# A change to a kernel

A Trainium2 kernel in raw Bass. Each change is traced through the code before it is run; then its result is given, and at the end why.

## The inputs

From the reference program:

~~~python
kernel_name = 'mk_adj_ffn_d1_adj_r2_ca9358'
_drawn_inputs = setup_inputs
def setup_inputs(seed: int=0):
    np.random.seed(seed)
    _w = jnp.asarray
    def _rec_inputs():
        import jax
        import jax.numpy as jnp
        _gk = jax.random.key(seed)
        x = -0.0002928 + 1 * jax.random.normal(jax.random.fold_in(_gk, 1), (64, 128, 128), jnp.float32)
        _w = (1.0 + jnp.arange(128, dtype=jnp.float32)) ** (-0.5)
        _w = _w / _w.mean()
        _pij = jnp.clip(0.015625 * _w[:, None] * _w[None, :], 0.0, 1.0)
        _a = jax.random.uniform(jax.random.fold_in(_gk, 2), (64, 128, 128)) < _pij
        _af = _a.astype(jnp.float32)
        adj = _af
        return (x, adj)
    x, adj = _rec_inputs()
    def _L0_gnn_setup():
        import jax, jax.numpy as jnp
        import numpy as np
        ALPHA = 0.2
        NEG = -9000000000000000.0
        key = jax.random.key(seed)
        k1, k2, k3, k4 = jax.random.split(key, 4)
        B, N, F_in, F_out = (8, 1024, 128, 128)
        x = jax.random.normal(k1, (B, N, F_in), dtype=jnp.float32)
        adj = (jax.random.uniform(k2, (B, N, N)) < 0.05).astype(jnp.float32)
        W = jax.random.normal(k3, (F_in, F_out), jnp.float32) * (1.414 * np.sqrt(2.0 / (F_in + F_out)))
        a = jax.random.normal(k4, (2 * F_out, 1), jnp.float32) * (1.414 * np.sqrt(2.0 / (2 * F_out + 1)))
        return {'input': x, 'adj': adj, 'W': W, 'a': a}
    _L0_gnn_all = _L0_gnn_setup()
    _L0_gnn_in = {k: v for k, v in _L0_gnn_all.items() if k in ('W', 'a')}
    del _L0_gnn_all
    def _L0_ffn_setup():
        import jax, jax.numpy as jnp
        import numpy as np
        TOP_K = 2
        key = jax.random.key(seed)
        ks = jax.random.split(key, 4)
        B, L, D, H, E = (8, 2048, 128, 512, 8)
        s = 0.02
        return {'x': jax.random.normal(ks[0], (B, L, D), jnp.float32), 'Wg': jax.random.normal(ks[1], (D, E), jnp.float32) * s, 'bg': jnp.zeros((E,), jnp.float32), 'W1': jax.random.normal(ks[2], (E, D, H), jnp.float32) * s, 'b1': jnp.zeros((E, H), jnp.float32), 'W2': jax.random.normal(ks[3], (E, H, D), jnp.float32) * s, 'b2': jnp.zeros((E, D), jnp.float32)}
    _L0_ffn_all = _L0_ffn_setup()
    _L0_ffn_in = {k: v for k, v in _L0_ffn_all.items() if k in ('Wg', 'bg', 'W1', 'b1', 'W2', 'b2')}
    del _L0_ffn_all
    return {'x': x, 'adj': adj, 'L0_gnn_W': _L0_gnn_in['W'], 'L0_gnn_a': _L0_gnn_in['a'], 'L0_ffn_Wg': _L0_ffn_in['Wg'], 'L0_ffn_bg': _L0_ffn_in['bg'], 'L0_ffn_W1': _L0_ffn_in['W1'], 'L0_ffn_b1': _L0_ffn_in['b1'], 'L0_ffn_W2': _L0_ffn_in['W2'], 'L0_ffn_b2': _L0_ffn_in['b2']}
def setup_inputs(seed=0):
    import zlib
    import numpy as np
    out = dict(_drawn_inputs(seed))
    spreads = {'L0_ffn_bg': (0.0, 0.1), 'L0_ffn_b1': (0.0, 0.595), 'L0_ffn_b2': (0.0, 0.1)}
    factors = {}
    for name, (base, spread) in spreads.items():
        noise = np.random.default_rng([zlib.crc32(name.encode()), seed]).standard_normal(out[name].shape)
        drawn = base * np.exp(spread * noise) if base else spread * noise
        out[name] = jnp.asarray(drawn.astype(out[name].dtype))
    for name, factor in factors.items():
        out[name] = (out[name] * factor).astype(out[name].dtype)
    return out
~~~

## The kernel

This version passes the check below. Parts that the changes do not touch are left out, as marked.

~~~python
from contextlib import ExitStack
import concourse.bass as bass
from concourse import mybir
ALU = mybir.AluOpType
ACT = mybir.ActivationFunctionType
AX = mybir.AxisListType
F32 = mybir.dt.float32
F32R = mybir.dt.float32r
I32 = mybir.dt.int32
BF16 = mybir.dt.bfloat16
P = 128
ALPHA = 0.2
NEG = -9000000000000000.0
EPS = 1e-5
LOW = -3.0e38
def gat_moe(nc, x, adj, W, a, Wg, bg, W1, b1, W2, b2, out):
    B, N, D = x.shape
    E, _, H = W1.shape
    T = B * N
    G = 4
    NB = B // G
    C = H // P
    K = 2
    TILES = 4
    QUAD = TILES * P
    HALF = QUAD // 2
    REGION = T + QUAD
    SPARE = E - 1
    def sure(batches):
        return -(-(K * batches * G * N - E * (QUAD - 1)) // QUAD)
    EARLY = [6, 8, 10, 12, 14, NB]
    FULL = sure(NB)
    HALVES = FULL - (-(K * T - E * (HALF - 1)) // HALF) - FULL * QUAD // HALF
    NQ = HALVES + (K * T - FULL * QUAD - (HALVES - FULL) * HALF) // P + E - 1
    PHASES = [(b, 0 if k == 0 else sure(EARLY[k - 1]), sure(b)) for k, b in enumerate(EARLY)] + [(NB, FULL, HALVES), (NB, HALVES, NQ)]
    def tiles(unit):
        return TILES if unit < FULL else TILES // 2 if unit < HALVES else 1
    def rows_of(unit):
        return tiles(unit) * P
    ZONE = 13
    STEPS = NB + 5
    LOADED = [(0, 1)] + [(q, min(q + 4, NQ)) for q in range(1, NQ, 4)]
    ROW = D + 2
    TOKEN, SECOND = D, D + 1
    assert N == P and D == P and NB % 2 == 0 and H % P == 0 and E * C + E <= P
    x_dram = x.rearrange("(b g) n d -> b n g d", g=G)
    adj_dram = adj.rearrange("(b g) n d -> b n g d", g=G)
    out_dram = out.rearrange("(b g) n d -> b n g d", g=G)
    with ExitStack() as ctx:
        def sb(name, shape, dt=F32):
            return ctx.enter_context(nc.sbuf_tensor(name, shape, dt))
        def sem(name):
            return ctx.enter_context(nc.semaphore(name))
        rows_dram = nc.dram_tensor("rows_dram", (E * REGION + SPARE * QUAD, ROW), F32, kind="Internal").ap()
        w_dram = nc.dram_tensor("w_dram", (E, P, 2, H), F32, kind="Internal").ap()
        y_dram = nc.dram_tensor("y_dram", (K * T + (E + E) * QUAD, D), F32, kind="Internal").ap()
        y_load = y_dram[0:K * T, :].rearrange("(b n r) d -> b n (r d)", n=N, r=G * K)
        bank = [ctx.enter_context(nc.psum_tensor(f"bank{i}", [P, 512], F32)) for i in range(8)]
# ... lines 59 to 65 left out
        a_sum = sb("a_sum", [D, 1])
        w_gate = sb("w_gate", [P, E])
        b_gate = sb("b_gate", [P, E])
        WS = 3
        w1_now = sb("w1_now", [P, WS, 2, H], F32R)
        W2S = 6
        w2_now = sb("w2_now", [P, W2S, H])
        b_rows = sb("b_rows", [E * C + E, P])
        b1_cols = sb("b1_cols", [P, E, C])
        b2_cols = sb("b2_cols", [P, E])
        x_all = sb("x_all", [P, B, D])
        MASKS = 3
        mask = sb("mask", [P, MASKS, G, N])
        centre = sb("centre", [P, P])
        w_centred = sb("w_centred", [P, D + 1])
        RING = 3
        adj_ring = sb("adj_ring", [P, RING, G, N])
        xT_here = sb("xT_here", [P, G, N])
        filler = sb("filler", [P, 512], BF16)
        h_sb = sb("h_sb", [P, 2, G, D + 1])
        attT = sb("attT", [P, G, N])
        att = sb("att", [P, G, N])
        exp_u = sb("exp_u", [P, G, D])
        xe = sb("xe", [P, G, D])
        xn2T = sb("xn2T", [P, G, N])
        act_h = sb("act_h", [P, 2, C, QUAD])
        WR = 2
        YS = 8
        y_sb = sb("y_sb", [P, YS, TILES, D])
        w_raw = y_sb[:].rearrange("p y t d -> p (y t d)")[:, 0:WR * H].rearrange("p (r h) -> p r h", r=WR)
        w_parts = y_sb[:].rearrange("p y t d -> p (y t d)")[:, WR * H:3 * WR * H].rearrange("p (r k h) -> p r k h", r=WR, k=2).bitcast(F32R)
# ... lines 97 to 99 left out
        WT = 6
# ... lines 101 to 118 left out
        SLOTS = 6
        pay = sb("pay", [P, SLOTS, G, ROW])
        logits = sb("logits", [P, B, E])
        MOST = 2 * G
# ... lines 123 to 126 left out
        key = sb("key", [P, K, MOST])
# ... lines 128 to 138 left out
        token = sb("token", [P, B])
# ... lines 140 to 144 left out
        AHEAD = 4
        y_in = y_buf[:, 0:AHEAD * G * K * D].rearrange("p (a g k d) -> p a g k d", a=AHEAD, g=G, k=K)
        NR = max(end - start for _, start, end in PHASES)
        quad_i = sb("quad_i", [P, NR], I32)
        quad = sb("quad", [P, NR])
# ... lines 150 to 160 left out
        LOADS = 4
        xg = sb("xg", [P, LOADS, TILES, ROW])
        DESTS = 16
        dest = sb("dest", [P, DESTS, TILES], I32)
        yT = sb("yT", [P, 2, QUAD])
        XS = 8
# ... lines 167 to 191 left out
        logit_done, logit_copied = sem("logit_done"), sem("logit_copied")
        route, scanned, seated, seats_read, placed = sem("route"), sem("scanned"), sem("seated"), sem("seats_read"), sem("placed")
        sent = [sem(f"sent{i}") for i in range(SLOTS)]
        experts_known = sem("experts_known")
        gap_exp, gates_made = sem("gap_exp"), sem("gates_made")
        xg_in = [sem(f"xg_in{i}") for i in range(LOADS)]
        dest_made = sem("dest_made")
        gT_done, gT_high, gT_low = sem("gT_done"), sem("gT_high"), sem("gT_low")
        pre_done, gelu_done, out_done = sem("pre_done"), sem("gelu_done"), sem("out_done")
        yT_copied, y_done, y_copied = sem("yT_copied"), sem("y_done"), sem("y_copied")
        scattered = [sem(f"scattered{i}") for i in range(YS)]
        y_rows_in = [sem(f"y_rows_in{i}") for i in range(AHEAD)]
        y1_gated, first_added, both_added = sem("y1_gated"), sem("first_added"), sem("both_added")
        out_sent = [sem(f"out_sent{i}") for i in range(AHEAD)]
        HEAD, SOFT = 3, 10
        ALONE = 6
        GROUPS = [(j, j + 1) for j in range(ALONE)] + [(j, j + 2) for j in range(ALONE, NB - 2, 2)] + [(NB - 2, NB - 1), (NB - 1, NB)]
        def wait(eng, semaphore, value):
            if value > 0:
                eng.wait_ge(semaphore, value)
        def flat(ap):
            return ap.rearrange("p g d -> p (g d)")
        def some(t, j):
            return t[:, j * G:(j + 1) * G, :]
        def norms(t):
            lo = 0 if 0 <= t < NB else 1
            hi = 2 if 0 <= t - 3 < NB else 1
            return (lo, hi) if lo < hi else None
        def pair(k):
            return [e for e in (2 * k, 2 * k + 1) if 0 <= e < E]
        def group_ending(j):
            return next((n for n, (_, end) in enumerate(GROUPS) if end == j + 1), None)
        def used(slot):
            return len(range(slot, NB, SLOTS))
        def iterations(t):
            return [2 * (t - ZONE), 2 * (t - ZONE) + 1] if t >= ZONE else []
        AFTER = 2 * (STEPS - ZONE)
        def u_bank(j):
            return 1
        def landed(q):
            return 16 * sum(tiles(k) for k in range(q % YS, q + 1, YS)) if q >= 0 else 0
        def out_bank(q):
            return 0 if q >= FULL and q % 2 else 7
        def phase_of(quad):
            return next(k for k, (_, _, end) in enumerate(PHASES) if quad < end)
        def phase_after(n):
            return next((k for k, (batches, _, _) in enumerate(PHASES) if batches == GROUPS[n][1]), None)
        def load_of(quad):
            return next((k for k, (start, _) in enumerate(LOADED) if start == quad), None)
        def register_of(quad):
            return 0 if quad == 0 else 1 + (quad - 1) // 4 % 2 * 4 + (quad - 1) % 4
        def column(t, reg, c):
            return t[:, bass.ds(reg, 1), c:c + 1].rearrange("p o c -> p (o c)")
        block = ctx.enter_context(nc.Block())
        @block.sync
        def _(sp):
            sp.dma_start(w_gat, W).then_inc(const_in, 16)
            for t in range(2):
                sp.dma_start(a_both[:, t:t + 1], a[t * D:(t + 1) * D, :]).then_inc(const_in, 16)
            sp.dma_start(w_gate[:], Wg).then_inc(const_in, 16)
            sp.dma_start(b_gate[:], bg.partition_broadcast(P)).then_inc(const_in, 16)
            for t in range(NB):
                wait(sp, mv_made, t - XS + 1)
                sp.dma_start(some(x_all, t), x_dram[t]).then_inc(x_in[t % XS], 16)
                wait(sp, mask_made, t - RING + 1)
                sp.dma_start(adj_ring[:, t % RING], adj_dram[t]).then_inc(adj_in[t % RING], 16)
                for e in pair(t - 2):
                    wait(sp, w_low, e - WR + 1)
                    sp.dma_start(w_raw[:, e % WR], W1[e]).then_inc(w_in[e % WR], 16)
                for e in pair(t - 3):
                    sp.wait_ge(w_low, e + 1)
                    sp.dma_start(w_dram[e], w_parts[:, e % WR].bitcast(F32)).then_inc(w_out[e % WR], 16)
                if t == 0:
                    sp.dma_start(b_rows[0:E * C, :], b1.rearrange("e (c p) -> (e c) p", p=P)).then_inc(bias_in, 16)
                    sp.dma_start(b_rows[E * C:E * C + E, :], b2).then_inc(bias_in, 16)
                if t == 2:
                    sp.wait_ge(pad_step, 3)
                    sp.dma_start(rows_dram[E * REGION:E * REGION + SPARE * QUAD, :].rearrange("(e p t) c -> p e (t c)", p=P, t=TILES),
                                 pad[:, 0:SPARE].rearrange("p e t c -> p e (t c)")).then_inc(spare_out, 16)
            start_at = [sp.alloc_register(f"row_at{i}") for i in range(9)]
            of_expert = [sp.alloc_register(f"weights_of{i}") for i in range(9)]
            for r in range(WR):
                sp.wait_ge(w_out[r], 16 * E // WR)
            for i in range(NQ):
                phase = phase_of(i)
                batches, first_quad, _ = PHASES[phase]
                if i == FULL - 1:
                    sp.wait_ge(pad_made, 1)
                    sp.wait_ge(experts_known, len(PHASES))
                    pad_at = [sp.alloc_register(f"pad_at{e}") for e in range(E)]
                    sp.load(pad_at[0:E], pad_row[0:1, 0:E])
                    for e in range(E):
                        at_row = sp.snap(pad_at[e], min_val=0, max_val=E * REGION - QUAD)
                        sp.dma_start(rows_dram[bass.ds(at_row, QUAD), :].rearrange("(p t) c -> p (t c)", t=TILES),
                                     pad[:, e].rearrange("p t c -> p (t c)")).then_inc(pads_out, 16)
                if i == first_quad:
                    sp.wait_ge(experts_known, phase + 1)
                    for s in range(SLOTS):
                        sp.wait_ge(sent[s], 16 * K * G * len(range(s, batches, SLOTS)))
                    if i == FULL:
                        sp.wait_ge(pads_out, 16 * E)
                        sp.wait_ge(spare_out, 16)
                if load_of(i) is not None:
                    start, end = LOADED[load_of(i)]
                    sp.load(start_at[register_of(start):register_of(end - 1) + 1], start_i[0:1, start:end])
                    sp.load(of_expert[register_of(start):register_of(end - 1) + 1], expert_i[0:1, start:end])
                s = i % LOADS
                wait(sp, gT_done, i - LOADS + 1)
                wait(sp, dest_made, i - LOADS + 1)
                at_row = sp.snap(start_at[register_of(i)], min_val=0, max_val=E * REGION + (SPARE - 1) * QUAD)
                sp.dma_start(xg[:, s, 0:tiles(i)].rearrange("p t c -> p (t c)"),
                             rows_dram[bass.ds(at_row, rows_of(i)), :].rearrange("(p t) c -> p (t c)", t=tiles(i))).then_inc(xg_in[s], 16)
                whose = sp.snap(of_expert[register_of(i)], min_val=0, max_val=E - 1)
                if i < FULL:
                    wait(sp, pre_done, (i - WS + 1) * C)
                    sp.dma_start(w1_now[:, i % WS].rearrange("p k h -> p (k h)").bitcast(F32),
                                 w_dram[bass.ds(whose, 1)].rearrange("o p k h -> (o p) (k h)")).then_inc(w1_here[i % WS], 16)
                else:
                    wait(sp, pre_done, (i - WT + 1) * C if i - WT >= FULL else 0)
                    sp.dma_start(w1_small[:, (i - FULL) % WT],
                                 W1[bass.ds(whose, 1)].rearrange("o p h -> (o p) h")).then_inc(small_here[(i - FULL) % WT], 16)
# ... lines 313 to 315 left out
            for s in range(YS):
                sp.wait_ge(scattered[s], landed(max(q for q in range(NQ) if q % YS == s)))
            def fetch(j):
                sp.dma_start(y_in[:, j % AHEAD].rearrange("p g k d -> p (g k d)"), y_load[j]).then_inc(y_rows_in[j % AHEAD], 16)
# ... lines 320 to 330 left out
        def _(pool):
# ... lines 332 to 351 left out
            pool.memset(reset[:, :, 0:1], 0.0)
            for dst, src in ((rev[:], rev_i[:]), (base[:], base_i[:]), (at[:], base_i[:]), (token[:], token_i[:]), (quad[:], quad_i[:])):
                last = pool.tensor_copy(dst, src)
            last.then_inc(tables_made, 1)
            pool.memset(y_buf[:], 0.0).then_inc(pad_step, 1)
            pool.wait_ge(pad_step, 1)
            pool.memset(pad[:, :, :, SECOND:SECOND + 1].rearrange("p e t c -> p e (t c)"), -1.0)
            pool.tensor_copy(pad[:, :, :, TOKEN], pad_i[:]).then_inc(pad_step, 1)
            pool.wait_ge(pad_step, 2)
            pool.tensor_copy(pad_i[:], pad[:, :, :, TOKEN]).then_inc(pad_step, 1)
            pool.wait_ge(tables_made, 1)
            def scatter_out(q):
                pool.wait_ge(dest_made, q + 1)
                pool.wait_ge(y_copied, q + 1)
                for t in range(tiles(q)):
                    pool.indirect_dma_start(
                        y_dram, bass.IndirectOffsetOnAxis(ap=dest[:, q % DESTS, t:t + 1], axis=0),
                        y_sb[:, q % YS, t, :], None).then_inc(scattered[q % YS], 16)
            def rows_before(t):
                if t < ZONE or t == STEPS - 2:
                    return 0
                return iterations(t)[0] - 1 if t < STEPS - 2 else iterations(t)[0] - 3
            out_next = 0
            for t in range(STEPS):
                for e in pair(t - 2):
                    pool.wait_ge(w_high, e + 1)
                    pool.tensor_tensor(w_parts[:, e % WR, 1], w_raw[:, e % WR], w_parts[:, e % WR, 0].bitcast(F32), ALU.subtract
                                       ).then_inc(w_low, 1)
                if t == 3:
                    pool.wait_ge(spare_out, 16)
                    pool.tensor_scalar(pad[:, :, :, TOKEN], pad[:, :, :, TOKEN], float(E * QUAD), None, ALU.add
                                       ).then_inc(pad_made, 1)
                n = group_ending(t - 5)
                if n is not None:
                    for q in range(out_next, rows_before(t)):
                        scatter_out(q)
                    out_next = max(out_next, rows_before(t))
                    start, end = GROUPS[n]
                    pool.wait_ge(placed, n + 1)
                    pool.wait_ge(normed2, end)
                    for j in range(start, end):
                        for g in range(G):
                            for k in range(K):
                                pool.indirect_dma_start(
                                    rows_dram, bass.IndirectOffsetOnAxis(ap=row_i[:, k, j * G + g:j * G + g + 1], axis=0),
                                    pay[:, j % SLOTS, g, :], None).then_inc(sent[j % SLOTS], 16)
            for q in range(out_next, NQ):
                scatter_out(q)
            for j in range(NB):
# ... lines 401 to 404 left out
        def _(act):
# ... lines 406 to 416 left out
            def exps(t):
                def has(k):
                    return 0 <= t - k < NB
                if norms(t - 1):
                    lo, hi = norms(t - 1)
                    s = (t - 1) % 2
                    wait(act, mv_made, min(t, NB))
                    wait(act, mv2_made, min(t - 3, NB))
                    act.activation(log_var[:, lo:hi], mv[:, s, lo:hi, :, 1], ACT.Ln, bias=eps[:]).then_inc(log_made, 1)
                    act.wait_ge(log_made, t)
                    act.activation(guess[:, lo:hi], log_var[:, lo:hi], ACT.Exp, scale=-0.5).then_inc(guess_made, 1)
                if has(2):
                    j = t - 2
# ... lines 430 to 437 left out
            def copy_xT(j):
                if 0 <= j < NB:
                    act.wait_ge(xT_done, j + 1)
                    wait(act, h_done, j)
                    act.activation(flat(xT_here), bank[0][:], ACT.Copy).then_inc(xT_copied, 1)
            def normalise2(j):
                if 0 <= j < NB:
                    act.wait_ge(back_made, j + 4)
                    wait(act, sent[j % SLOTS], 16 * K * G * (j // SLOTS))
                    for g in range(G):
                        last = act.activation(pay[:, j % SLOTS, g, 0:D], x_all[:, j * G + g, :], ACT.Identity,
                                              bias=back[:, (j + 3) % 2, 1, g:g + 1], scale=rstd[:, (j + 3) % 2, 1, g:g + 1])
                    last.then_inc(normed2, 1)
            def copy_aT(j):
                if 0 <= j < NB:
                    act.wait_ge(aT_done, j + 1)
                    wait(act, u_done, j)
                    act.activation(flat(attT), bank[3 if j + 2 < ZONE else 0][:], ACT.Copy).then_inc(aT_copied, 1)
            def copy_h(j):
                if 0 <= j < NB:
                    act.wait_ge(h_done, j + 1)
                    wait(act, u_done, j - 1)
                    wait(act, soft_step, (j - 2) * SOFT + 1)
                    act.wait_ge(back_made, j + 1)
                    home, other = (5, 7) if j + 1 < ZONE else (0, 2)
                    for g in range(G):
                        source = bank[other][:, 0:D + 1] if g == 3 else bank[home][:, g * (D + 1):(g + 1) * (D + 1)]
                        last = act.activation(h_sb[:, j % 2, g], source, ACT.Copy, scale=rstd[:, j % 2, 0, g:g + 1])
                    last.then_inc(h_copied, 1)
            def copy_x2T(j):
                if 0 <= j < NB:
                    act.wait_ge(x2T_done, j + 1)
                    wait(act, logit_done, j)
                    act.activation(flat(xn2T), bank[4 if j + 4 < ZONE else 0][:], ACT.Copy).then_inc(x2T_copied, 1)
            def scale_mask(j):
                if 0 <= j < NB:
                    act.wait_ge(soft_step, j * SOFT + SOFT)
                    wait(act, aT_done, j)
                    for g in range(G):
                        last = act.activation(att[:, g, :], mask[:, j % MASKS, g, :], ACT.Identity, bias=att_b[:, g:g + 1],
                                              scale=att_a[:, g:g + 1])
                    last.then_inc(att_done, 1)
            for t in range(ZONE):
                exps(t)
                copy_xT(t - 1)
                scale_mask(t - 2)
                copy_h(t - 1)
                copy_aT(t - 2)
                normalise2(t - 4)
                for e in pair(t - 2):
                    wait(act, w_out[e % WR], 16 * (e // WR))
                    act.wait_ge(w_in[e % WR], 16 * (e // WR) + 16)
                    act.activation(w_parts[:, e % WR, 0], w_raw[:, e % WR], ACT.Copy).then_inc(w_high, 1)
                copy_x2T(t - 4)
            regs = [act.alloc_register(f"bias_of{i}") for i in range(9)]
            def turned_high(q):
                act.wait_ge(gT_done, q + 1)
                wait(act, pre_done, (q - 1) * C)
                if q < FULL:
                    act.activation(xT_hi[:, q % 2], bank[3][:], ACT.Copy).then_inc(gT_high, 1)
                else:
                    act.activation(xT[:, q % 2, 0:rows_of(q)], bank[3][:, 0:rows_of(q)], ACT.Copy).then_inc(gT_high, 1)
            def gelu(i, c):
                if c == 0 and load_of(i) is not None:
                    start, end = LOADED[load_of(i)]
                    act.wait_ge(experts_known, phase_of(end - 1) + 1)
                    act.load(regs[register_of(start):register_of(end - 1) + 1], expert_i[0:1, start:end])
                which_expert = act.snap(regs[register_of(i)], min_val=0, max_val=E - 1)
                act.wait_ge(pre_done, i * C + c + 1)
                wait(act, out_done, (i - 2) * C + c + 1)
                act.activation(act_h[:, i % 2, c, 0:rows_of(i)], bank[5 + c % 2][:, 0:rows_of(i)], ACT.Gelu, bias=column(b1_cols, which_expert, c)
                               ).then_inc(gelu_done, 1)
            turned_high(0)
            for t in range(ZONE, STEPS):
                i, following = iterations(t)
                gelu(i, 0)
                gelu(i, 1)
# ... lines 515 to 530 left out
            for i in range(AFTER, NQ):
                for c in range(C):
                    gelu(i, c)
                    if c == 1 and i + 1 < NQ:
                        turned_high(i + 1)
            act.wait_ge(placed, len(GROUPS))
            act.activation(gap[:], gap[:], ACT.Exp).then_inc(gap_exp, 1)
            act.wait_ge(gates_made, 1)
# ... lines 539 to 545 left out
        def _(dve):
# ... lines 547 to 550 left out
            def link(instruction):
                done[0] += 1
                instruction.then_inc(route, 1)
                dve.wait_ge(route, done[0])
            def linked(instruction):
                done[0] += 1
                mark = done[0]
                instruction.then_inc(route, 1)
                yield
                dve.wait_ge(route, mark)
            def choose(n, k):
# ... lines 562 to 565 left out
                def over_experts(ap):
                    return ap.unsqueeze(2).to_broadcast([P, m, E])
# ... lines 568 to 577 left out
                if n > 0:
                    before = (GROUPS[n - 1][1] - GROUPS[n - 1][0]) * G
                    yield from linked(dve.tensor_copy(member[:, :, 0:1], upto[:, :, before:before + 1]))
                yield from linked(dve.tensor_tensor(member[:, :, 1:m + 1], chosen[:, 0, 0:m].rearrange("p b e -> p e b"),
                                       chosen[:, 1, 0:m].rearrange("p b e -> p e b"), ALU.add))
                wait(dve, seated, n)
                w = MOST + 1
                for e in range(E if m < MOST else 1):
                    v = [t[:, e, 0:m + 1] if m < MOST else t[:].rearrange("p e b -> p (e b)") for t in (upto, reset, member)]
                    last = dve.tensor_tensor_scan(v[0], v[1], v[2], 0.0, ALU.mult, ALU.add)
                last.then_inc(scanned, 1)
            def choice(n):
                if n is not None:
                    dve.wait_ge(logit_copied, GROUPS[n][1])
                    yield from choose(n, 0)
                    yield from choose(n, 1)
            def further(chain):
                next(chain, None)
            def place(n):
                start, end = GROUPS[n]
                m = (end - start) * G
                graphs = slice(start * G, end * G)
                dve.wait_ge(seated, n + 1)
                dve.tensor_copy(total[:], bank[2][:, 328:328 + E])
                dve.tensor_tensor(seat[:, 0:m].rearrange("p b e -> p e b"),
                                  bank[2][:, 192:192 + E * m].rearrange("p (e b) -> p e b", e=E),
                                  base[:, 0:E].unsqueeze(2).to_broadcast([P, E, m]), ALU.add).then_inc(seats_read, 1)
                dve.wait_ge(seats_read, n + 1)
                link(dve.tensor_tensor(picked[:, :, 0:m], chosen[:, :, 0:m],
                                       seat[:, 0:m].unsqueeze(1).to_broadcast([P, K, m, E]), ALU.mult))
                link(dve.tensor_reduce(row[:, :, 0:m], picked[:, :, 0:m], AX.X, ALU.add))
                dve.tensor_copy(row_i[:, :, graphs], row[:, :, 0:m])
                dve.tensor_tensor(gap[:, graphs], first[:, 1, 0:m], first[:, 0, 0:m], ALU.subtract)
                s = start % SLOTS
                for j in range(start, end):
                    wait(dve, sent[j % SLOTS], 16 * K * G * (j // SLOTS))
                dve.tensor_copy(pay[:, s:s + end - start, :, TOKEN], token[:, graphs].rearrange("p (s g) -> p s g", g=G))
                dve.tensor_scalar(pay[:, s:s + end - start, :, SECOND], key[:, 1, 0:m].rearrange("p (s g) -> p s g", g=G),
                                  -1.0, float(E), ALU.mult, ALU.add).then_inc(placed, 1)
            newton_steps = [0]
            def front(t, parts=(0, 1)):
                def has(k):
                    return 0 <= t - k < NB
                j0, j2 = t, t - 2
                together = len(parts) == 2
                if has(2):
                    e2 = j2 % 2
                    w = [weigh[:, k, :] for k in range(5)]
                rooted = norms(t - 1)
                if rooted:
                    s1, of = (t - 1) % 2, slice(*rooted)
                    variance, mean = mv[:, s1, of, :, 1], mv[:, s1, of, :, 0]
                def row_stats(g):
                    return dve.bn_stats(stats[:, g, :], x_all[:, j0 * G + g, :])
                def row_aggr(g):
                    return dve.bn_aggr(mv[:, j0 % 2, 0, g, :], stats[:, g, :])
                if 0 in parts:
# ... lines 635 to 637 left out
                    if has(2):
                        dve.wait_ge(h_copied, j2 + 1)
                        dve.scalar_tensor_tensor(leaky[:], h_sb[:, e2, :, D], ALPHA, h_sb[:, e2, :, D], ALU.mult, ALU.max
                                                 ).then_inc(soft_step, 1)
                    if has(0):
                        row_stats(1)
                    if has(2):
                        dve.wait_ge(soft_step, j2 * SOFT + 1)
                        dve.tensor_scalar(shift[:, 0, :], leaky[:], -NEG, 0.0, ALU.add, ALU.min).then_inc(soft_step, 1)
                    if has(0):
                        row_stats(2)
                    if has(2):
                        dve.tensor_scalar(shift[:, 1, :], leaky[:], -NEG, 0.0, ALU.add, ALU.max).then_inc(soft_step, 1)
                    if has(0):
                        row_stats(3).then_inc(stats_made, 1)
# ... lines 653 to 663 left out
                if has(2):
                    dve.wait_ge(soft_exp, j2 + 1)
                    dve.tensor_tensor(expo[:], expo[:], alone[:, e2], ALU.max).then_inc(soft_step, 1)
                if has(0) and together:
                    dve.wait_ge(stats_made, j0 + 1)
# ... lines 669 to 674 left out
                if has(2):
                    dve.wait_ge(soft_step, j2 * SOFT + HEAD + 1)
                    dve.tensor_tensor(weigh[:, 0:2, :], expo[:], edges[:, e2], ALU.mult).then_inc(soft_step, 1)
                if has(0) and together:
                    row_aggr(1)
# ... lines 680 to 698 left out
                if has(2):
                    dve.wait_ge(soft_step, j2 * SOFT + HEAD + 4)
                    dve.reciprocal(w[3], w[2]).then_inc(soft_step, 1)
                    dve.wait_ge(soft_step, j2 * SOFT + HEAD + 5)
                    dve.tensor_tensor(att_b[:], expo[:, 1, :], w[3], ALU.mult).then_inc(soft_step, 1)
                    dve.tensor_tensor(att_a[:], w[4], w[3], ALU.mult).then_inc(soft_step, 1)
            def scale_mask(j2):
                if 0 <= j2 < NB:
                    dve.wait_ge(soft_step, j2 * SOFT + SOFT)
                    wait(dve, aT_done, j2)
                    for g in range(G):
                        last = dve.tensor_scalar(att[:, g, :], mask[:, j2 % MASKS, g, :], att_a[:, g:g + 1], att_b[:, g:g + 1],
                                                 ALU.mult, ALU.add)
                    last.then_inc(att_done, 1)
            def copy_logits(j5):
                if 0 <= j5 < NB:
                    dve.wait_ge(logit_done, j5 + 1)
                    dve.tensor_tensor(some(logits, j5), bank[2][:, 144:144 + G * E].rearrange("p (g e) -> p g e", g=G),
                                      b_gate[:].unsqueeze(1).to_broadcast([P, G, E]), ALU.add).then_inc(logit_copied, 1)
            def elu_low(j3):
                if 0 <= j3 < NB:
                    dve.wait_ge(u_exp, j3 + 1)
                    dve.scalar_tensor_tensor(flat(xe), flat(exp_u), 1.0, flat(some(x_all, j3)), ALU.min, ALU.add
                                             ).then_inc(elu_made, 1)
            def elu_high(j3):
                if 0 <= j3 < NB:
                    dve.wait_ge(elu_made, j3 + 1)
                    dve.scalar_tensor_tensor(flat(some(x_all, j3)), bank[u_bank(j3)][:], 0.0, flat(xe), ALU.max, ALU.add
                                             ).then_inc(x2_done, 1)
            def make_mask(j0):
                if 0 <= j0 < NB:
                    dve.wait_ge(adj_in[j0 % RING], j0 // RING * 16 + 16)
                    wait(dve, att_done, j0 - MASKS + 1)
                    dve.tensor_scalar(mask[:, j0 % MASKS], adj_ring[:, j0 % RING], 0.0, None, ALU.is_gt).then_inc(mask_made, 1)
            def back_part(t, chain=iter(())):
                def has(k):
                    return 0 <= t - k < NB
# ... lines 736 to 759 left out
            def plan(p):
# ... lines 761 to 781 left out
                if not full:
                    link(dve.tensor_copy(pad_row[:], ends[:]))
                dve.scalar_tensor_tensor(start_i[:, start:end], quad[:, 0:number], float(unit), start_f[:, 0:number], ALU.mult, ALU.add
                                         ).then_inc(experts_known, 1)
                dve.wait_ge(experts_known, p + 1)
                if full:
                    link(dve.tensor_tensor(before, left, upto_left, ALU.subtract))
                    link(dve.tensor_scalar(before, before, float(number), 0.0, ALU.add, ALU.max))
                    link(dve.tensor_tensor(before, before, left, ALU.min))
                    link(dve.scalar_tensor_tensor(at[:, 0:E], before, float(unit), at[:, 0:E], ALU.mult, ALU.add))
            def plan_after(n):
                if n is not None and phase_after(n) is not None:
                    plan(phase_after(n))
            for t in range(ZONE):
                n = group_ending(t - 5)
                chain = choice(n)
                front(t)
                copy_logits(t - 5)
                elu_low(t - 3)
                further(chain)
                further(chain)
                make_mask(t)
                further(chain)
                elu_high(t - 3)
                back_part(t, chain)
                for _ in chain:
                    pass
                if n is not None:
                    place(n)
                plan_after(group_ending(t - 6))
            regs = [dve.alloc_register(f"bias2_of{i}") for i in range(9)]
            def turned_low(q):
                if q >= FULL:
                    return
                dve.wait_ge(gT_high, q + 1)
                wait(dve, pre_done, (q - 1) * C)
                dve.tensor_tensor(xT_lo[:, q % 2], bank[3][:], xT_hi[:, q % 2].bitcast(F32), ALU.subtract).then_inc(gT_low, 1)
            def find_dest(q):
                s = q % LOADS
                dve.wait_ge(xg_in[s], q // LOADS * 16 + 16)
                wait(dve, scattered[(q - DESTS) % YS], landed(q - DESTS))
                n = tiles(q)
                dve.scalar_tensor_tensor(dest[:, q % DESTS, 0:n], xg[:, s, 0:n, SECOND], expert[:, q:q + 1], xg[:, s, 0:n, TOKEN],
                                         ALU.is_equal, ALU.add).then_inc(dest_made, 1)
            def add_bias(q):
                if q < 0:
                    return
                if load_of(q) is not None:
                    start, end = LOADED[load_of(q)]
                    dve.load(regs[register_of(start):register_of(end - 1) + 1], expert_i[0:1, start:end])
                of_expert = dve.snap(regs[register_of(q)], min_val=0, max_val=E - 1)
                dve.wait_ge(out_done, (q + 1) * C)
                wait(dve, y_done, q - 1)
                dve.tensor_scalar(yT[:, q % 2, 0:rows_of(q)], bank[out_bank(q)][:, 0:rows_of(q)], b2_cols[:, bass.ds(of_expert, 1)], None, ALU.add
                                  ).then_inc(yT_copied, 1)
            def copy_y(q):
                if q < 0:
                    return
                dve.wait_ge(y_done, q + 1)
                wait(dve, scattered[q % YS], landed(q - YS))
                dve.tensor_copy(flat(y_sb[:, q % YS, 0:tiles(q)]), bank[4][:, 0:rows_of(q)]).then_inc(y_copied, 1)
# ... lines 843 to 878 left out
            link(dve.reciprocal(gate[:, 0, :], gate[:, 1, :]))
            dve.tensor_tensor(gate[:, 1, :], gap[:], gate[:, 0, :], ALU.mult).then_inc(gates_made, 1)
            for j in range(NB):
                dve.wait_ge(y_rows_in[j % AHEAD], j // AHEAD * 16 + 16)
# ... lines 883 to 888 left out
        def _(pe):
# ... lines 890 to 900 left out
            def logits_of(j):
                if 0 <= j < NB:
                    pe.wait_ge(x2T_copied, j + 1)
                    wait(pe, logit_copied, j)
                    wait(pe, seats_read, sum(end <= j for _, end in GROUPS))
                    if j + 4 >= ZONE:
                        pe.wait_ge(h_copied, min(j + 4, NB))
                    for g in range(G):
                        last = pe.matmul(bank[2][:, 144 + g * E:144 + (g + 1) * E], xn2T[:, g, :], w_gate[:], start=True, stop=True)
                    last.then_inc(logit_done, 1)
            def turn_x(j):
                if 0 <= j < NB:
                    pe.wait_ge(x_in[j % XS], j // XS * 16 + 16)
                    wait(pe, xT_copied, j)
                    if j + 1 >= ZONE:
                        pe.wait_ge(aT_copied, j)
                    for g in range(G):
                        last = pe.transpose(bank[0][:, g * N:(g + 1) * N], x_all[:, j * G + g, :], ident[:])
                    last.then_inc(xT_done, 1)
            def features(j):
                if 0 <= j < NB:
                    pe.wait_ge(xT_copied, j + 1)
                    wait(pe, h_copied, j)
                    if j + 1 >= ZONE:
                        wait(pe, logit_copied, j - 3)
                        wait(pe, seats_read, sum(end <= j - 4 for _, end in GROUPS))
                    home, other = (5, 7) if j + 1 < ZONE else (0, 2)
                    pe.matmul(bank[other][:, 0:D + 1], xT_here[:, 3, :], w_centred[:], start=True, stop=True)
                    for g in range(3):
                        last = pe.matmul(bank[home][:, g * (D + 1):(g + 1) * (D + 1)], xT_here[:, g, :], w_centred[:], start=True, stop=True)
                    last.then_inc(h_done, 1)
            def turn_attention(j):
                if 0 <= j < NB:
                    pe.wait_ge(att_done, j + 1)
                    wait(pe, aT_copied, j)
                    if j + 2 >= ZONE:
                        pe.wait_ge(x2T_copied, j - 2)
                    for g in range(G):
                        last = pe.transpose(bank[3 if j + 2 < ZONE else 0][:, g * N:(g + 1) * N], att[:, g, :], ident[:])
                    last.then_inc(aT_done, 1)
            def attend(j):
                if 0 <= j < NB:
                    pe.wait_ge(aT_copied, j + 1)
                    pe.wait_ge(h_copied, j + 1)
                    earlier = [k for k in range(j) if u_bank(k) == u_bank(j)]
                    if earlier:
                        pe.wait_ge(x2_done, earlier[-1] + 1)
                    for g in range(G):
                        last = pe.matmul(bank[u_bank(j)][:, g * D:(g + 1) * D], attT[:, g, :], h_sb[:, j % 2, g, 0:D],
                                         start=True, stop=True)
                    last.then_inc(u_done, 1)
            def turn_x2(j):
                if 0 <= j < NB:
                    pe.wait_ge(normed2, j + 1)
                    wait(pe, x2T_copied, j)
                    if j + 4 >= ZONE:
                        pe.wait_ge(aT_copied, min(j + 3, NB))
                        pe.wait_ge(h_copied, min(j + 4, NB))
                    for g in range(G):
                        last = pe.transpose(bank[4 if j + 4 < ZONE else 0][:, g * N:(g + 1) * N], pay[:, j % SLOTS, g, 0:D], ident[:])
                    last.then_inc(x2T_done, 1)
            def seats(n):
                if n is not None:
                    m = (GROUPS[n][1] - GROUPS[n][0]) * G
                    pe.wait_ge(scanned, n + 1)
                    wait(pe, seats_read, n)
                    if GROUPS[n][1] + 4 >= ZONE:
                        pe.wait_ge(h_copied, min(GROUPS[n][1] + 4, NB))
                    pe.matmul(bank[2][:, 328:328 + E], ones[:], upto[:, :, m], start=True, stop=True)
                    pe.matmul(bank[2][:, 192:192 + E * m], lower[:], member[:, :, 1:m + 1], start=True, stop=False)
                    pe.matmul(bank[2][:, 192:192 + E * m], ones[:], upto[:, :, 0:m], start=False, stop=True).then_inc(seated, 1)
            pe.wait_ge(bias_copied, 1)
            pe.wait_ge(wc_copied, 1)
            def fill(t, times):
                if t >= 1:
                    for _ in range(times):
                        pe.matmul(bank[6][:], filler[:, 0:P], filler[:], start=True, stop=True)
# ... lines 978 to 990 left out
            def turn(q):
                if q >= NQ:
                    return
                pe.wait_ge(xg_in[q % LOADS], q // LOADS * 16 + 16)
                wait(pe, gT_low, min(q, FULL))
                if q > FULL:
                    pe.wait_ge(gT_high, q)
                if q == 0:
                    pe.wait_ge(aT_copied, ZONE - 2)
                for t in range(tiles(q)):
                    last = pe.transpose(bank[3][:, t * P:(t + 1) * P], xg[:, q % LOADS, t, 0:D], ident[:])
                last.then_inc(gT_done, 1)
            def up(q, c):
# ... lines 1004 to 1008 left out
                if q == 0 and c == 0:
                    pe.wait_ge(h_copied, ZONE - 1)
                hidden = slice(c * P, (c + 1) * P)
                w_high_c, w_low_c = (w1_now[:, q % WS, k, hidden] for k in range(2))
# ... lines 1013 to 1022 left out
            def down(q, c):
                if not 0 <= q < NQ:
                    return
                wait(pe, yT_copied, q if out_bank(q) == out_bank(q - 1) else q - 1)
                pe.wait_ge(w2_here[q % W2S], q // W2S * 16 + 16)
                pe.wait_ge(gelu_done, q * C + c + 1)
                pe.matmul(bank[out_bank(q)][:, 0:rows_of(q)], w2_now[:, q % W2S, c * P:(c + 1) * P], act_h[:, q % 2, c, 0:rows_of(q)],
                          start=c == 0, stop=c == C - 1).then_inc(out_done, 1)
            def back_turn(q):
                if not 0 <= q < NQ:
                    return
                pe.wait_ge(yT_copied, q + 1)
                wait(pe, y_copied, q)
                if q == 0:
                    pe.wait_ge(x2T_copied, ZONE - 4)
                for t in range(tiles(q)):
                    last = pe.transpose(bank[4][:, t * P:(t + 1) * P], yT[:, q % 2, t * P:(t + 1) * P], ident[:])
                last.then_inc(y_done, 1)
# ... lines 1041 to 1082 left out
_INS = ['x', 'adj', 'L0_gnn_W', 'L0_gnn_a', 'L0_ffn_Wg', 'L0_ffn_bg', 'L0_ffn_W1', 'L0_ffn_b1', 'L0_ffn_W2', 'L0_ffn_b2']
def kernel(**inputs):
# ... lines 1085 to 1090 left out
    for name in _INS:
        a = _np.ascontiguousarray(inputs[name])
        arrays[f"in_{name}_dram"] = a
        args.append(nc.dram_tensor(f"in_{name}_dram", a.shape, _mybir.dt.from_np(a.dtype), kind="ExternalInput").ap())
    shape = inputs['x'].shape
    args.append(nc.dram_tensor("out_0_dram", shape, _mybir.dt.float32, kind="ExternalOutput").ap())
# ... lines 1097 to 1100 left out
~~~

## The check

Each version is built for the chip and then run in the instruction-level simulator with its race detector on. The run must end, and the outputs must be finite and agree with the reference within bounds. A version can fail by a data race, a semaphore race, a deadlock, NaN or inf, wrong values, a read of memory that it has not written, or a refusal by the build. The simulator fills memory that was never written with NaN and refuses most reads of bytes that still belong to an earlier tile.

## Change 1, to the kernel above

~~~diff
--- before.py
+++ after.py
@@ -28,7 +28,7 @@
     SPARE = E - 1
     def sure(batches):
         return -(-(K * batches * G * N - E * (QUAD - 1)) // QUAD)
-    EARLY = [6, 8, 10, 12, 14, NB]
+    EARLY = [5, 7, 9, 11, 13, 15, NB]
     FULL = sure(NB)
     HALVES = FULL - (-(K * T - E * (HALF - 1)) // HALF) - FULL * QUAD // HALF
     NQ = HALVES + (K * T - FULL * QUAD - (HALVES - FULL) * HALF) // P + E - 1
@@ -37,9 +37,10 @@
         return TILES if unit < FULL else TILES // 2 if unit < HALVES else 1
     def rows_of(unit):
         return tiles(unit) * P
-    ZONE = 13
+    ZONE = 12
     STEPS = NB + 5
-    LOADED = [(0, 1)] + [(q, min(q + 4, NQ)) for q in range(1, NQ, 4)]
+    FIRST = sure(EARLY[0])
+    LOADED = [(0, FIRST)] + [(q, min(q + 4, NQ)) for q in range(FIRST, NQ, 4)]
     ROW = D + 2
     TOKEN, SECOND = D, D + 1
     assert N == P and D == P and NB % 2 == 0 and H % P == 0 and E * C + E <= P
@@ -78,7 +79,7 @@
         mask = sb("mask", [P, MASKS, G, N])
         centre = sb("centre", [P, P])
         w_centred = sb("w_centred", [P, D + 1])
-        RING = 3
+        RING = 4
         adj_ring = sb("adj_ring", [P, RING, G, N])
         xT_here = sb("xT_here", [P, G, N])
         filler = sb("filler", [P, 512], BF16)
@@ -204,8 +205,8 @@
         y1_gated, first_added, both_added = sem("y1_gated"), sem("first_added"), sem("both_added")
         out_sent = [sem(f"out_sent{i}") for i in range(AHEAD)]
         HEAD, SOFT = 3, 10
-        ALONE = 6
-        GROUPS = [(j, j + 1) for j in range(ALONE)] + [(j, j + 2) for j in range(ALONE, NB - 2, 2)] + [(NB - 2, NB - 1), (NB - 1, NB)]
+        ALONE = 5
+        GROUPS = [(j, j + 1) for j in range(ALONE)] + [(j, j + 2) for j in range(ALONE, NB - 1, 2)] + [(NB - 1, NB)]
         def wait(eng, semaphore, value):
             if value > 0:
                 eng.wait_ge(semaphore, value)
@@ -239,7 +240,7 @@
         def load_of(quad):
             return next((k for k, (start, _) in enumerate(LOADED) if start == quad), None)
         def register_of(quad):
-            return 0 if quad == 0 else 1 + (quad - 1) // 4 % 2 * 4 + (quad - 1) % 4
+            return quad if quad < FIRST else FIRST + (quad - FIRST) // 4 % 2 * 4 + (quad - FIRST) % 4
         def column(t, reg, c):
             return t[:, bass.ds(reg, 1), c:c + 1].rearrange("p o c -> p (o c)")
         block = ctx.enter_context(nc.Block())
@@ -268,8 +269,8 @@
                     sp.wait_ge(pad_step, 3)
                     sp.dma_start(rows_dram[E * REGION:E * REGION + SPARE * QUAD, :].rearrange("(e p t) c -> p e (t c)", p=P, t=TILES),
                                  pad[:, 0:SPARE].rearrange("p e t c -> p e (t c)")).then_inc(spare_out, 16)
-            start_at = [sp.alloc_register(f"row_at{i}") for i in range(9)]
-            of_expert = [sp.alloc_register(f"weights_of{i}") for i in range(9)]
+            start_at = [sp.alloc_register(f"row_at{i}") for i in range(FIRST + 8)]
+            of_expert = [sp.alloc_register(f"weights_of{i}") for i in range(FIRST + 8)]
             for r in range(WR):
                 sp.wait_ge(w_out[r], 16 * E // WR)
             for i in range(NQ):
@@ -368,9 +369,7 @@
                         y_dram, bass.IndirectOffsetOnAxis(ap=dest[:, q % DESTS, t:t + 1], axis=0),
                         y_sb[:, q % YS, t, :], None).then_inc(scattered[q % YS], 16)
             def rows_before(t):
-                if t < ZONE or t == STEPS - 2:
-                    return 0
-                return iterations(t)[0] - 1 if t < STEPS - 2 else iterations(t)[0] - 3
+                return max(iterations(t)[0] - (1 if t < STEPS - 1 else 3), 0) if t >= ZONE else 0
             out_next = 0
             for t in range(STEPS):
                 for e in pair(t - 2):
@@ -489,7 +488,7 @@
                     act.wait_ge(w_in[e % WR], 16 * (e // WR) + 16)
                     act.activation(w_parts[:, e % WR, 0], w_raw[:, e % WR], ACT.Copy).then_inc(w_high, 1)
                 copy_x2T(t - 4)
-            regs = [act.alloc_register(f"bias_of{i}") for i in range(9)]
+            regs = [act.alloc_register(f"bias_of{i}") for i in range(FIRST + 8)]
             def turned_high(q):
                 act.wait_ge(gT_done, q + 1)
                 wait(act, pre_done, (q - 1) * C)
@@ -608,12 +607,16 @@
                 link(dve.tensor_reduce(row[:, :, 0:m], picked[:, :, 0:m], AX.X, ALU.add))
                 dve.tensor_copy(row_i[:, :, graphs], row[:, :, 0:m])
                 dve.tensor_tensor(gap[:, graphs], first[:, 1, 0:m], first[:, 0, 0:m], ALU.subtract)
-                s = start % SLOTS
                 for j in range(start, end):
                     wait(dve, sent[j % SLOTS], 16 * K * G * (j // SLOTS))
-                dve.tensor_copy(pay[:, s:s + end - start, :, TOKEN], token[:, graphs].rearrange("p (s g) -> p s g", g=G))
-                dve.tensor_scalar(pay[:, s:s + end - start, :, SECOND], key[:, 1, 0:m].rearrange("p (s g) -> p s g", g=G),
-                                  -1.0, float(E), ALU.mult, ALU.add).then_inc(placed, 1)
+                runs = [(start, end)] if start % SLOTS + end - start <= SLOTS else [(j, j + 1) for j in range(start, end)]
+                for lo, hi in runs:
+                    slots = slice(lo % SLOTS, lo % SLOTS + hi - lo)
+                    dve.tensor_copy(pay[:, slots, :, TOKEN], token[:, lo * G:hi * G].rearrange("p (s g) -> p s g", g=G))
+                    last = dve.tensor_scalar(pay[:, slots, :, SECOND],
+                                             key[:, 1, (lo - start) * G:(hi - start) * G].rearrange("p (s g) -> p s g", g=G),
+                                             -1.0, float(E), ALU.mult, ALU.add)
+                last.then_inc(placed, 1)
             newton_steps = [0]
             def front(t, parts=(0, 1)):
                 def has(k):
@@ -809,7 +812,7 @@
                 if n is not None:
                     place(n)
                 plan_after(group_ending(t - 6))
-            regs = [dve.alloc_register(f"bias2_of{i}") for i in range(9)]
+            regs = [dve.alloc_register(f"bias2_of{i}") for i in range(FIRST + 8)]
             def turned_low(q):
                 if q >= FULL:
                     return
~~~

### Trace

1. The hunks in order.
- EARLY becomes [5,7,9,11,13,15,16]. This alters PHASES and, with it, `experts_known` thresholds.
- ZONE 13→12 moves the switch of PSUM banks 0/2/3/4/5/7. FIRST and LOADED regroup register loads from `start_i` and `expert_i`.
- RING 3→4: `adj_ring` and the indices of `adj_in`.
- ALONE 5 and GROUPS: `pay`, `sent`, `placed`, bank 2.
- `register_of` and four register arrays of FIRST+8.
- `rows_before`: the order of Pool's scatters.
- `place`: pair writes of `pay` split where slots wrap.

2. Constants. sure(b) = ceil((1024b−4088)/512) = 2b−7, so FULL = 25. HALVES = 25+57−50 = 32 and NQ = 32+14+7 = 53. The new phases are (5,0,3), (7,3,7), (9,7,11), (11,11,15), (13,15,19), (15,19,23), (16,23,25), (16,25,32), (16,32,53), nine in all. NR stays 21. FIRST = 3, and LOADED is (0,3), (3,7), …, (19,23), (23,27), …, (51,53).

3. Registers. `register_of(3..6)` = 3..6, `register_of(7..10)` = 7..10, and 11..14 returns to 3..6. The maximum is 10 and 11 are allocated. Unit 23 gives (20//4)%2 = 1, so 7..10, contiguous through 26. SP now holds 11+11+8 = 30 against 26 before. The Trainium skill does not say how many are available.

4. Groups. They are (0,1)…(4,5), (5,7), (7,9), (9,11), (11,13), (13,15), (15,16), which cover 0..15 once. `group_ending(t-5)` fires at t=5..9, 11, 13, 15, 17, 19, 20. Every early phase count 5,7,…,15,16 is some group's end, so `phase_after` finds each of phases 0 to 6.

5. Does a pair overrun `pay`? Start 5 gives 5+2 = 7 > 6 and is split into slots 5 and 0; start 11 does the same. Starts 7, 9, 13 use slots 1–2, 3–4, 1–2. The `key` slice (lo−start)*G picks columns 0:4 then 4:8, and `token` takes lo*G:hi*G. One `placed` increment remains, on the last instruction; the tensor_copy and tensor_scalar before it are on the same in-order Vector queue. `wait(dve, sent[j % SLOTS], 16 * K * G * (j // SLOTS))` runs for both j before either run. The wrap is closed.

6. Could normalise2 stall against the larger groups? j=11 runs at t=15 and needs slot 5's first use, j=5, sent by Pool at t=11. j=13 at t=17 needs j=7, sent at t=13. Neither waits on a later step.

7. Bank hand-over. `aT_copied, ZONE - 2` = 10 covers j=0..9, exactly those with j+2 < 12 on bank 3. `h_copied, ZONE - 1` = 11 covers j=0..10 on banks 5 and 7. `x2T_copied, ZONE - 4` = 8 covers j=0..7 on bank 4. All three are formulas in ZONE and match.

8. Bank 2 and the new groups. `features(j)` waits `seats_read` for groups with end ≤ j−4; at t=14, j=13, that means end ≤ 9, the group placed at t=13. `seats` waits `h_copied` min(end+4, NB): for (7,9) that is 13, features of j=12 at the same t=13. The spacing suits odd steps as it suited even ones.

9. Scatter pacing. `rows_before` gives 1, 5, 9, 13 at t=13, 15, 17, 19 and 16−3 = 13 at t=20. Reusing `y_sb` slot q%8 for copy_y(8) needs scatter 0, issued at t=13. copy_y(16), the furthest plausible in-loop one, needs scatter 8, issued at t=17. DESTS=16 is looser. No cycle appears from these.

10. Is a unit wanted before its phase is planned? plan(k) runs at t=10+2k in DVE's stream: plan(0) at 10, plan(1) at 12, plan(5) at 20. Step t handles units 2(t−12) and 2(t−12)+1. At t=12 those are 0 and 1, and phase 0 also supplies unit 2; unit 3 is first needed at t=13. At t=20 the units are 16 and 17, unit 18 is in phase 4, and 19 waits for plan(5). A look-ahead of one unit fits exactly; two in find_dest before plan would cycle. The printed tail shows `turned_high(i + 1)`, one unit ahead; DVE's loop body is left out.

11. LOADED (23,27) crosses FULL=25. At i=23 SP waits `experts_known` 7 and then loads `start_i[0:1, 23:27]`. Columns 25 and 26 come from plan(7), which raises it to 8. The wait for `len(PHASES)` sits at i==24, one iteration later. Before the change (25,29) came after that wait. ACT is covered: it waits `phase_of(end - 1) + 1` = 8. Is SP covered by another chain?

12. At i=22 SP has waited `pre_done` (22−3+1)*4 = 80, so up(19,3) is complete. In PE order, with turn(20) inside iteration 19 as ACT's `turned_high(i + 1)` at c==1 suggests, `wait(pe, gT_low, min(q, FULL))` demands gT_low 20, hence DVE's turned_low(19). The DVE loop's units end at 17, so turned_low(19) falls after STEPS, where plan(6) falls too (t=21). If plan(7) follows plan(6) directly, before unit 18's work, its own `dve.wait_ge(experts_known, p + 1)` puts its write before turned_low(19), and SP is ordered. If plan(7) is spread into unit 19's or 20's turn, SP reads columns 25–26 unordered. Those call sites, lines 843–878, are left out.

13. DVE's own load in add_bias(23) follows plan(7) in its stream if the plans precede unit 23, which SP's i=24 wait forces in any live schedule.

14. RING: the wait `mask_made, t - RING + 1` and the index t%4 agree with `adj_in[j0 % RING]` and j0//RING. The semaphore list is left out; RING is the natural length. Growth is 2 KiB per partition plus nothing else; the total cannot be formed.

15. Weighing. The wrap, the banks and the scatter order close on printed lines. The riskiest access is SP's load of `start_i` columns 25 and 26 at unit 23, with no direct wait; `wait(sp, pre_done, (i - WS + 1) * C)` together with gT_low probably orders it behind DVE's plans. If it does not, a data race on `start_i` comes first. The forecast is a narrow pass, with that race as the main alternative.

Verdict before the run: it passes the check (chance of passing: 57 in 100).

### Result

The version read memory that it had not written, or went out of bounds.

~~~text
RuntimeError: Attempt to read data for sbuf tensor start_i (id: 90) accessed memory that's partially uninitialized
~~~

## Trying a fix

Step 11 found this fault: the partly uninitialized read of start_i is SP's load of columns 23 to 26 from LOADED (23, 27), whose columns 25 and 26 lack plan(7). Step 12's chain did not order it. Cutting LOADED at FULL keeps every existing wait sufficient.

~~~diff
--- before.py
+++ after.py
@@ -41,5 +41,6 @@
     STEPS = NB + 5
     FIRST = sure(EARLY[0])
-    LOADED = [(0, FIRST)] + [(q, min(q + 4, NQ)) for q in range(FIRST, NQ, 4)]
+    LOAD_EDGES = sorted({0, *range(FIRST, NQ, 4), FULL, NQ})
+    LOADED = list(zip(LOAD_EDGES, LOAD_EDGES[1:]))
     ROW = D + 2
     TOKEN, SECOND = D, D + 1
~~~

Unit 23 now loads columns 23 and 24, which phase 6 supplies; (25, 27) follows SP's wait for all nine phases. Registers 7, 8 and 9, 10 stay contiguous, none is added, and each loading engine gains one pair of loads. ACT's wait before unit 23 drops to 7, so no deadlock is added. The left-out DVE tail could still hide a second fault from the changed ZONE. Chance of passing: 77 in 100.

The patched version passed the check.

The run confirms that ending a chunk at FULL lets the check pass, and the check found no second fault behind the first; the patched version was not run on a chip. It cures the fault. It gives up one longer chunk. "each loading engine gains one pair of loads" is false: SP gains two, ACT and DVE one each. SP could instead wait for `phase_of(end - 1) + 1`, as ACT does. Whether that form stays free of deadlock rests on where the left-out lines of DVE call plan(7).

## Why change 1 failed

`plan(p)` writes `start_i[:, start:end]` of its own phase, then raises `experts_known` to p+1, so a load may reach no further than the phase waited for. Before the change (21,25) ended at FULL. On a chip, an early read would leave stale bytes to choose units 25 and 26's gather rows, perhaps their weights; the Trainium skill's architecture overview calls unsynchronised access a real hazard.

The trace in hindsight. Step 11 found the load, its columns and the missing wait. Step 12 offered a chain through `pre_done` and `gT_low`, and said itself that the deciding call sites are left out. That chain needed turn(20) to precede up(19,3) and plan(7) to precede turned_low(19), neither of which is printed, and the failing run shows that SP was not held back. The false step is 15, which turned the open condition into "probably orders it" and a pass.

The printed code gave the better reading: ACT's load carries `phase_of(end - 1) + 1` and SP's does not, a contrast that step 11 itself drew.

Step 15 named the alternative as a data race; the checker met it as a read of unwritten columns, since plan(7)'s are their first writes.

To carry over. When a change regroups a chunked load or moves the phases that fill its source, list each chunk's last column against the phase the reader has waited for. Count an order as present only when a wait or an explicit drain covers that last column, directly or through a chain whose every link can be read in the code. A chain with a link that is only supposed leaves the question open.
